# A change to a kernel

A Trainium2 kernel in raw Bass. Each change is traced through the code before it is run; then its result is given, and at the end why.

## The inputs

From the reference program:

~~~python
kernel_name = 'mk_recurrent_d1_jaxref_r8_3ba1ff'
~~~

The reference program's inputs, by name, type and shape:

~~~text
L0_attn_hidden_states: float32 [16, 256, 128]
L0_attn_w_dec_attn: float32 [128, 128]
L0_attn_w_out: float32 [128, 256]
L0_attn_b_out: float32 [128]
L0_ffn_wqkv: float32 [2, 128, 1536]
L0_ffn_q_scale: float32 [2, 64]
L0_ffn_k_scale: float32 [2, 64]
L0_ffn_wo: float32 [2, 512, 128]
L0_ffn_ln_g: float32 [2, 128]
L0_ffn_ln_b: float32 [2, 128]
L0_ffn_w1: float32 [2, 128, 682]
L0_ffn_b1: float32 [2, 682]
L0_ffn_w2: float32 [2, 341, 128]
L0_ffn_b2: float32 [2, 128]
~~~

## The kernel

This version passes the check below. Parts that the changes do not touch are left out, as marked.

~~~python
import numpy as np
import concourse.bass as bass
from concourse import mybir
from contextlib import ExitStack
F32 = mybir.dt.float32
BF16 = mybir.dt.bfloat16
ALU = mybir.AluOpType
ACT = mybir.ActivationFunctionType
AXX = mybir.AxisListType.X
P = 128
BATCH = 16
SEQ = 256
TPS = SEQ // P
NT = BATCH * TPS
D = 128
HALF = D // 2
LAYERS = 2
HEADS = 8
DH = 64
# ... lines 20 to 22 left out
HID = int(D * 4 * 2 / 3)
HC = 114
NHC = 3
HSIZE = [HC, HC, HID - 2 * HC]
EPS = 1e-5
MASKED = -(2.0 ** 126)
QK_SCALE = 8.0
def program(nc, x, w_dec, w_outT, b_out, wqkv, qk_scale, wo, ln_gb, w1, b1, w2, b2,
            rope, masks, identity, out):
    with ExitStack() as ctx:
        def sb(name, shape, dt=F32):
            return ctx.enter_context(nc.sbuf_tensor(name, shape, dt))
        def sem(name):
            return ctx.enter_context(nc.semaphore(name))
        x_in = sb("x_in", [P, NT, D])
        x_res = sb("x_res", [P, NT, D])
        s_all = sb("s_all", [P, NT, D])
        h_shift = sb("h_shift", [P, NT, HALF])
        ident = sb("ident", [P, P])
        ident_bf = sb("ident_bf", [P, P], BF16)
        mask_f32 = sb("mask_f32", [P, 2 * 4 * P + 3 * P])
        mask_sb = sb("mask_sb", [P, 2 * 4 * P + 3 * P], BF16)
        win_mask = [mask_sb[:, t * 4 * P:(t + 1) * 4 * P] for t in range(TPS)]
        dec_mask = mask_sb[:, 8 * P:11 * P]
        rope_sb = sb("rope_sb", [P, 4, TPS, DH])
        rope_l = sb("rope_l", [P, 4, TPS, DH])
        qk_scale_sb = sb("qk_scale_sb", [P, LAYERS, 4, DH])
        w_dec_sb = sb("w_dec_sb", [P, D])
        w_out_sb = sb("w_out_sb", [P, 2, D])
        b_out_sb = sb("b_out_sb", [P, D])
        wqkv_sb = sb("wqkv_sb", [P, LAYERS, 3 * INNER])
        wo_sb = sb("wo_sb", [P, LAYERS, NCH, D])
# ... lines 55 to 59 left out
        w2_sb = sb("w2_sb", [HC, LAYERS, NHC, D])
        b2_sb = sb("b2_sb", [P, LAYERS, D])
        minus_half = sb("minus_half", [P, 2 * HEADS])
        stats = sb("stats", [P, TPS, 12])
        mean_var = sb("mean_var", [P, TPS, 2])
# ... lines 65 to 71 stand in the diff
        d_rden = sb("d_rden", [P, TPS])
        dp = sb("dp", [P, 3 * P])
        dpT = sb("dpT", [P, 3 * P])
        dctx = sb("dctx", [P, TPS, D])
        dctxT = sb("dctxT", [P, SEQ])
        x_stage = sb("x_stage", [P, TPS, D])
        hT = sb("hT", [P, SEQ + 1])
# ... lines 79 to 90 left out
        kT = sb("kT", [P, NCH, SEQ])
# ... lines 92 to 97 left out
        rden = sb("rden", [P, 2, 4])
        pT = sb("pT", [P, 2, 4 * P])
        o_sb = sb("o_sb", [P, INNER])
        oT = sb("oT", [P, NCH, P])
        hn = sb("hn", [P, TPS, D])
# ... lines 103 to 117 stand in the diff
        rstd_made = sem("rstd_made")
        xn_ready = sem("xn_ready")
        xn_saved = sem("xn_saved")
        xnT_ready = sem("xnT_ready")
# ... lines 122 to 129 stand in the diff
        drden_ready = sem("drden_ready")
        dpT_ready = sem("dpT_ready")
        dpT_copied = sem("dpT_copied")
        dctx_ready = sem("dctx_ready")
        dctx_scaled = sem("dctx_scaled")
        dctxT_ready = sem("dctxT_ready")
        dctxT_copied = sem("dctxT_copied")
        dout_ready = sem("dout_ready")
        tanh_done = sem("tanh_done")
# ... lines 139 to 158 left out
        v_copied = sem("v_copied")
# ... lines 160 to 176 left out
        hnT_ready = sem("hnT_ready")
        hnT_copied = sem("hnT_copied")
        up_ready = sem("up_ready")
        gelu_ready = sem("gelu_ready")
        hid_ready = sem("hid_ready")
# ... lines 182 to 191 stand in the diff
            return buf[:, bass.ds(TPS * s, TPS), :]
        def heads(ap):
            return ap.rearrange("p (h e) -> p h e", e=DH)
        def later(count):
            return not (isinstance(count, int) and count == 0)
        def swapped(ap):
            return ap.rearrange("p (h k e) -> p h k e", k=2, e=DH // 2)[:, :, ::-1, :]
        def table(i, t):
            return rope_l[:, i, t, :].unsqueeze(1).broadcast_to([P, HEADS, DH])
# ... lines 201 to 206 stand in the diff
            turn(-1, 1, {1, 2, 3, 4})
            with engine.Fori(0, BATCH - TPS) as s:
                for t in range(TPS):
                    turn(s, t, {0, 1, 2, 3, 4})
            turn(BATCH - 2, 0, {0, 1, 2, 3})
# ... lines 212 to 224 stand in the diff
            ]
            assert len(loads) == N_CONST
            for dst, src in loads:
                sp.dma_start(dst, src).then_inc(const_loaded, 16)
            with sp.Fori(0, LAYERS) as l:
                sp.wait_ge(seq_done, l * BATCH + BATCH)
                sp.dma_start(w1_sb[:], w1[bass.ds(l, 1)].rearrange("a p f -> (a p) f")).then_inc(w1_loaded, 16)
                with sp.Fori(0, BATCH) as s:
                    m = l * BATCH + s
                    sp.wait_ge(shifted, m * 32 + 32)
                    sp.wait_ge(x_done, m * TPS + TPS)
                    sp.dma_start(h_shift[1:P, bass.ds(TPS * s, TPS), :],
# ... lines 237 to 258 stand in the diff
                    pool.wait_ge(p_ready, 2 * n - 2)
                pool.tensor_tensor(rnorm[:, t, :], ssq_c[:], minus_half[:], ALU.pow).then_inc(rnorm_ready, 1)
            def q_sum(n, first):
                pool.wait_ge(qab_ready, n + 1)
                if not first:
                    pool.wait_ge(qT_ready, n)
                pool.tensor_tensor(qrot[:], qa[:], qb[:], ALU.add).then_inc(qrot_ready, 1)
            def k_sum(n, first):
                pool.wait_ge(kab_ready, n + 1)
                if not first:
                    pool.wait_ge(kT_ready, n)
                pool.tensor_tensor(krot[:], ka[:], kb[:], ALU.add).then_inc(krot_ready, 1)
            with pool.Fori(0, LAYERS) as l:
                n0 = l * NT
                pool.wait_ge(seq_done, l * BATCH + BATCH)
                def turn(s, t, steps):
                    n = n0 + TPS * s + t
                    if 2 in steps:
                        inverse_norms(t, n + 2, first=0 not in steps)
                        k_sum(n + 2, first=1 not in steps)
                    if 3 in steps:
                        q_sum(n + 3, first=2 not in steps)
                pipeline(pool, turn)
                with pool.Fori(0, BATCH) as s:
                    m = l * BATCH + s
                    inverse_std(m + BATCH)
                    pool.wait_ge(hn_ready, m + 1)
# ... lines 286 to 326 stand in the diff
            def token_shift(t, n):
                act.wait_ge(xT_ready, n + 1)
                act.activation(hT[0:HALF, t * P:(t + 1) * P], B[0][0:HALF, 0:P], ACT.Copy)
                act.activation(hT[HALF:P, t * P + 1:(t + 1) * P + 1], B[0][HALF:P, 0:P],
                               ACT.Copy).then_inc(hT_ready, 1)
            def squares(n, i, first):
                if not first:
# ... lines 334 to 336 left out
            def values(t, n, first, vmid_count):
                act.wait_ge(v_ready, n + 1)
                if not first:
# ... lines 340 to 342 left out
                act.activation(v_sb[:, t, :], B[2], ACT.Copy).then_inc(v_copied, 1)
            def q_transposed(n):
                act.wait_ge(qT_ready, n + 1)
                act.activation(qT[:].rearrange("p c n -> p (c n)"), B[6], ACT.Copy).then_inc(qT_copied, 1)
            def k_transposed(t, n):
                act.wait_ge(kT_ready, n + 1)
                act.activation(kT[:, :, t * P:(t + 1) * P], B[5].rearrange("p (c n) -> p c n", c=NCH),
                               ACT.Copy).then_inc(kT_copied, 1)
            def exps(t, n, e):
                act.wait_ge(nbias_ready, 2 * n + e + 1)
                for j in range(4):
                    h = 2 * j + e
                    ins = act.activation(prob[:, e, j * P:(j + 1) * P], B[3 + e][:, j * P:(j + 1) * P], ACT.Exp,
                                         bias=nbias[:, e, j:j + 1], scale=rnorm[:, t, h:h + 1],
                                         accum_out=den[:, e, j:j + 1])
                ins.then_inc(p_ready, 1)
            with act.Fori(0, LAYERS) as l:
                n0 = l * NT
                act.wait_ge(xn_saved, BATCH)
                act.wait_ge(seq_done, l * BATCH + BATCH)
                act.activation(x_stage[:], x_res[:, 0:TPS, :], ACT.Copy).then_inc(x_staged, TPS)
                def turn(s, t, steps):
                    n = n0 + TPS * s + t
                    u = 1 - t
                    if 0 in steps:
                        act.wait_ge(pTo_ready, n + 1)
                        act.activation(pT[:, 1, :], B[2], ACT.Copy).then_inc(pTo_copied, 1)
                    if 1 in steps:
                        exps(u, n + 1, 0)
                    if 3 in steps:
                        token_shift(u, n + 3)
                    if 1 in steps:
                        exps(u, n + 1, 1)
                    if 3 in steps:
                        squares(n + 3, 0, first=2 not in steps)
                    if 0 in steps:
                        act.wait_ge(oT_ready, n + 1)
                        act.activation(oT[:].rearrange("p c n -> p (c n)"), B[5], ACT.Copy).then_inc(oT_copied, 1)
                    if 3 in steps:
                        squares(n + 3, 1, first=2 not in steps)
                    if 2 in steps:
                        q_transposed(n + 2)
                        values(t, n + 2, first=0 not in steps, vmid_count=l * BATCH + s + 1)
                        k_transposed(t, n + 2)
                    if 4 in steps:
                        stage(s + 2, t, n + 4)
                pipeline(act, turn)
                def gelus(m):
                    for j in range(NHC):
                        act.wait_ge(up_ready, m * NHC + j + 1)
                        H = HSIZE[j]
                        act.activation(gl[0:H, j, :], B[j][0:H, SEQ:2 * SEQ], ACT.Gelu,
                                       bias=b1_l[0:H, NHC + j:NHC + j + 1]).then_inc(gelu_ready, 1)
                gelus(l * BATCH)
                with act.Fori(1, BATCH) as s:
# ... lines 398 to 419 stand in the diff
                for t in range(TPS):
                    ins = dve.bn_aggr(mean_var[:, t, :], stats[:, t, 0:6])
# ... lines 422 to 482 stand in the diff
                    dve.wait_ge(rnorm_ready, n)
                dve.tensor_reduce(ssq[:], sq[:], AXX, ALU.add).then_inc(ssq_summed, 1)
                dve.wait_ge(ssq_summed, n + 1)
                dve.tensor_scalar(ssq_c[:], ssq[:], 1e-24, None, ALU.max).then_inc(ssq_ready, 1)
            def rope_q(t, n, first):
                dve.wait_ge(sq_ready, 2 * n + 1)
                if not first:
                    dve.wait_ge(qrot_ready, n)
                dve.tensor_tensor(heads(qa[:]), heads(B[0]), table(0, t), ALU.mult)
                dve.tensor_tensor(qb[:].rearrange("p (h k e) -> p h k e", k=2, e=DH // 2), swapped(B[0]),
                                  table2(1, t), ALU.mult).then_inc(qab_ready, 1)
            def normed_k(t, n):
                dve.wait_ge(rnorm_ready, n + 1)
                dve.wait_ge(k_ready, n + 1)
                dve.tensor_tensor(heads(khat[:]), heads(B[1]),
                                  rnorm[:, t, HEADS:2 * HEADS].unsqueeze(2).broadcast_to([P, HEADS, DH]),
                                  ALU.mult).then_inc(khat_ready, 1)
            def rope_k(t, n, first):
                dve.wait_ge(khat_ready, n + 1)
                if not first:
                    dve.wait_ge(krot_ready, n)
                dve.tensor_tensor(heads(ka[:]), heads(khat[:]), table(2, t), ALU.mult)
                dve.tensor_tensor(kb[:].rearrange("p (h k e) -> p h k e", k=2, e=DH // 2), swapped(khat[:]),
                                  table2(3, t), ALU.mult).then_inc(kab_ready, 1)
            def middle_values(n):
                dve.wait_ge(v_copied, n + 1)
                dve.tensor_copy(v_mid[0:WIN, :], v_sb[0:WIN, 1, :])
                dve.tensor_copy(v_mid[WIN:P, :], v_sb[WIN:P, 0, :]).then_inc(vmid_ready, 1)
            def maxima(t, n, e):
# ... lines 512 to 515 left out
                dve.scalar_tensor_tensor(out=nbias[:, e, :], in0=smax[:, e, :], scalar=-1.0,
                                         in1=rnorm[:, t, e:HEADS:2], op0=ALU.mult,
                                         op1=ALU.mult).then_inc(nbias_ready, 1)
            with dve.Fori(0, LAYERS) as l:
                n0 = l * NT
                dve.wait_ge(seq_done, l * BATCH + BATCH)
                for i in range(4):
                    dve.tensor_tensor(rope_l[:, i], rope_sb[:, i],
                                            qk_scale_sb[:, bass.ds(l, 1), i, :].broadcast_to([P, TPS, DH]), ALU.mult)
# ... lines 525 to 527 left out
                def turn(s, t, steps):
                    n = n0 + TPS * s + t
                    u = 1 - t
                    if 0 in steps:
                        dve.wait_ge(p_ready, 2 * n + 2)
                        dve.reciprocal(rden[:], den[:]).then_inc(rden_ready, 1)
                        dve.wait_ge(pTe_ready, n + 1)
                        dve.tensor_copy(pT[:, 0, :], B[6]).then_inc(pTe_copied, 1)
                    if 1 in steps:
                        if t == 0:
                            middle_values(n + 1)
                        maxima(u, n + 1, 0)
                    if 2 in steps:
                        normed_k(t, n + 2)
                    if 1 in steps:
                        maxima(u, n + 1, 1)
                    if 0 in steps:
                        dve.wait_ge(rden_ready, n + 1)
                        dve.wait_ge(o_ready, n + 1)
                        dve.tensor_tensor(o_sb[:].rearrange("p (j e d) -> p j e d", e=2, d=DH),
                                          B[7].rearrange("p (j e d) -> p j e d", e=2, d=DH),
                                          rden[:].rearrange("p e j -> p j e").unsqueeze(3).broadcast_to([P, 4, 2, DH]),
                                          ALU.mult).then_inc(o_scaled, 1)
                    if 2 in steps:
                        rope_k(t, n + 2, first=1 not in steps)
                    if 3 in steps:
                        rope_q(u, n + 3, first=2 not in steps)
                        sums(n + 3, first=2 not in steps)
                    if 0 in steps:
                        dve.wait_ge(y_ready, n + 1)
                        xt = tile(x_res, TPS * s + t)
                        dve.tensor_tensor(xt, B[7][:, 0:D], xt, ALU.add).then_inc(x_done, 1)
                pipeline(dve, turn)
                def norm(s, m):
                    dve.wait_ge(shifted, 32 * m + 64)
                    dve.wait_ge(x_done, TPS * m + TPS)
                    for t in range(TPS):
                        dve.bn_stats(stats[:, t, 0:6], x_res[:, bass.ds(TPS * s + t, 1), 0:HALF].rearrange("p a d -> p (a d)"))
# ... lines 566 to 571 left out
                    dve.tensor_scalar(var_eps[:], mean_var[:, :, 1], EPS, None, ALU.add).then_inc(var_made, 1)
                def norm_apply(s, m, first=False):
                    dve.wait_ge(rstd_made, BATCH + m + 1)
                    if not first:
                        dve.wait_ge(hnT_ready, m)
                    for t in range(TPS):
                        norm_scale(hn[:, t, 0:HALF],
                                   x_res[:, bass.ds(TPS * s + t, 1), 0:HALF].rearrange("p a d -> p (a d)"), t)
                        norm_scale(hn[:, t, HALF:D], tile(h_shift, TPS * s + t), t, hn_ready if t == TPS - 1 else None)
                def normed(m):
                    dve.wait_ge(hnT_ready, m + 1)
                    dve.tensor_scalar(hnT[:], B[6][:, 0:SEQ], ln_l[:, 0:1], ln_l[:, 1:2], ALU.mult,
                                      ALU.add).then_inc(hnT_copied, 1)
                def hidden(m):
                    for j in range(NHC):
                        H = HSIZE[j]
                        dve.wait_ge(gelu_ready, m * NHC + j + 1)
                        dve.scalar_tensor_tensor(out=hidT[0:H, j, :], in0=B[j][0:H, 0:SEQ],
                                                 scalar=b1_l[0:H, j:j + 1],
                                                 in1=gl[0:H, j, :], op0=ALU.add, op1=ALU.mult).then_inc(hid_ready, 1)
                def added(s, m):
                    dve.wait_ge(b2_added, m + 1)
                    dve.wait_ge(down_ready, m + 1)
                    xp = pair(x_res, s)
                    dve.tensor_tensor(xp, psum[:, 3:5, 0:D], xp, ALU.add).then_inc(seq_done, 1)
                norm(0, l * BATCH)
                norm_apply(0, l * BATCH, first=True)
                norm(1, l * BATCH + 1)
                normed(l * BATCH)
                def turn(s, ahead):
                    m = l * BATCH + s
                    if ahead > 0:
                        norm_apply(s + 1, m + 1)
                    hidden(m)
                    if ahead > 0:
                        normed(m + 1)
                    if ahead > 1:
                        norm(s + 2, m + 2)
                    added(s, m)
                with dve.Fori(0, BATCH - 2) as s:
# ... lines 612 to 694 stand in the diff
                    pe.wait_ge(qab_ready, n)
                    pe.wait_ge(sq_ready, 2 * n - 1)
                pe.transpose(B[0][:, 0:P], x_stage[:, t, :], ident[:]).then_inc(xT_ready, 1)
            def project(l, t, i, ready):
# ... lines 699 to 701 left out
            def transpose4(bank, src, inc):
                for c in range(4):
                    ins = pe.transpose(bank[:, c * P:(c + 1) * P], src[:, c * P:(c + 1) * P], ident[:])
                ins.then_inc(inc, 1)
            def scores(t, n, e):
# ... lines 707 to 710 left out
                pe.matmul(S, ident_bf[:], win_mask[t], start=True, stop=False, skip_group_check=True)
                for j in range(4):
                    o = slice(j * P, (j + 1) * P)
                    if t == 0:
                        ins = pe.matmul(S[:, o], qT[r, j, :], kT[r, j, 0:P], start=False, stop=j == 3,
                                        skip_group_check=True)
                    else:
                        pe.matmul(S[0:WIN, o].rearrange("p (w k) -> p w k", w=2), qT[r, j, 0:WIN],
                                  kT[r, j, :].rearrange("p (w k) -> p w k", k=WIN)[:, 2:0:-1, :], start=False,
                                  stop=j == 3, skip_group_check=True)
                        ins = pe.matmul(S[WIN:P, o], qT[r, j, WIN:P], kT[r, j, P:2 * P], start=False, stop=j == 3,
                                        skip_group_check=True)
                ins.then_inc(s_ready, 1)
            def apply_values(t, n, s_count):
                pe.wait_ge(v_copied, n + 1)
# ... lines 726 to 736 left out
            def output(l, n):
                pe.wait_ge(oT_copied, n + 1)
                for c in range(NCH):
                    ins = pe.matmul(B[7][:, 0:D], oT[:, c, :],
# ... lines 741 to 743 left out
            with pe.Fori(0, LAYERS) as l:
                n0 = l * NT
                pe.wait_ge(seq_done, l * BATCH + BATCH)
                def turn(s, t, steps):
                    n = n0 + TPS * s + t
                    u = 1 - t
# ... lines 750 to 758 stand in the diff
                        scores(u, n + 1, 0)
                    if 2 in steps:
                        if 0 in steps:
                            pe.wait_ge(pTo_copied, n + 1)
                        elif 1 in steps:
                            pe.wait_ge(v_copied, n + 2)
                        project(l, t, 2, v_ready)
                    if 3 in steps:
                        x_transpose(u, n + 3, first=2 not in steps)
                    if 1 in steps:
                        scores(u, n + 1, 1)
                    if 0 in steps:
                        apply_values(t, n, l * BATCH + s + 1)
                    if 3 in steps:
                        pe.wait_ge(hT_ready, n + 4)
                        project(l, u, 0, q_ready)
                    if 0 in steps:
                        pe.wait_ge(o_scaled, n + 1)
                        transpose4(B[5], o_sb, oT_ready)
                    if 3 in steps:
                        if 2 in steps:
                            pe.wait_ge(khat_ready, n + 3)
                        project(l, u, 1, k_ready)
                    if 2 in steps:
                        pe.wait_ge(qrot_ready, n + 3)
                        transpose4(B[6], qrot, qT_ready)
                    if 0 in steps:
                        output(l, n)
                    if 2 in steps:
                        pe.wait_ge(krot_ready, n + 3)
                        transpose4(B[5], krot, kT_ready)
                pipeline(pe, turn)
                def hn_transpose(m):
                    pe.wait_ge(hn_ready, m + 1)
                    for t in range(TPS):
                        ins = pe.transpose(B[6][:, t * P:(t + 1) * P], hn[:, t, :], ident[:])
                    ins.then_inc(hnT_ready, 1)
                def up(m):
                    pe.wait_ge(hnT_copied, m + 1)
                    for j in range(NHC):
                        H = HSIZE[j]
                        pe.matmul(B[j][0:H, SEQ:2 * SEQ], w1_sb[:, HID + j * HC:HID + j * HC + H], hnT[:], start=True,
                                  stop=True)
                        pe.matmul(B[j][0:H, 0:SEQ], w1_sb[:, j * HC:j * HC + H], hnT[:], start=True,
                                  stop=True).then_inc(up_ready, 1)
                def down(m):
                    pe.wait_ge(seq_done, BATCH + m)
                    for j in range(NHC):
                        H = HSIZE[j]
                        pe.wait_ge(hid_ready, m * NHC + j + 1)
                        for t in range(TPS):
                            ins = pe.matmul(B[3 + t][:, 0:D], hidT[0:H, j, t * P:(t + 1) * P],
# ... lines 811 to 814 left out
                pe.wait_ge(x_done, n0 + NT)
# ... lines 816 to 822 left out
def constants():
    a, b = np.arange(WIN)[:, None], np.arange(WIN)[None, :]
    causal, band, none = b <= a, b >= a, np.zeros((WIN, WIN), bool)
    first = np.block([[causal, none], [band, causal]])
# ... lines 827 to 831 left out
    masks = np.where(seen, 0.0, MASKED).astype(np.float32)
# ... lines 833 to 844 left out
    rope = tables.reshape(4, TPS, P, DH).transpose(2, 0, 1, 3)
    return (np.ascontiguousarray(rope, dtype=np.float32), np.ascontiguousarray(masks),
            np.eye(P, dtype=np.float32))
def kernel(**inputs):
# ... lines 849 to 856 left out
    rope, masks, identity = constants()
# ... lines 858 to 881 left out
~~~

## The check

Each version is built for the chip and then run in the instruction-level simulator with its race detector on. The run must end, and the outputs must be finite and agree with the reference within bounds. A version can fail by a data race, a semaphore race, a deadlock, NaN or inf, wrong values, a read of memory that it has not written, or a refusal by the build. The simulator fills memory that was never written with NaN and refuses most reads of bytes that still belong to an earlier tile.

## Change 1, to the kernel above

~~~diff
--- before.py
+++ after.py
@@ -65,7 +65,7 @@
         var_eps = sb("var_eps", [P, TPS])
         rstd = sb("rstd", [P, TPS])
         xn = sb("xn", [P, TPS, D])
-        xnT = sb("xnT", [P, SEQ])
+        xnT = sb("xnT", [P, 2, SEQ])
         dq = sb("dq", [P, SEQ])
         d_nmax = sb("d_nmax", [P, TPS])
         d_den = sb("d_den", [P, TPS])
@@ -103,15 +103,16 @@
         hnT = sb("hnT", [P, SEQ])
         gl = sb("gl", [HC, NHC, SEQ])
         hidT = sb("hidT", [HC, NHC, SEQ])
-        gate = sb("gate", [P, 2, 4 * D])
-        fin = sb("fin", [P, 2, 4 * D])
+        gate = sb("gate", [P, NT // 4, 4 * D])
         psum = ctx.enter_context(nc.psum_tensor("psum", [P, 8, 512], F32))
         B = [psum[:, i, :] for i in range(8)]
         seq_done = sem("seq_done")
-        x_loaded = sem("x_loaded")
+        x_loaded = [sem(f"x_loaded{i}") for i in range(3)]
+        dec_loaded = sem("dec_loaded")
         const_loaded = sem("const_loaded")
         w1_loaded = sem("w1_loaded")
-        const_made = sem("const_made")
+        half_made = sem("half_made")
+        masks_made = sem("masks_made")
         shifted = sem("shifted")
         aggregated = sem("aggregated")
         var_made = sem("var_made")
@@ -122,8 +123,6 @@
         xnT_copied = sem("xnT_copied")
         dq_ready = sem("dq_ready")
         dq_copied = sem("dq_copied")
-        u_ready = sem("u_ready")
-        u_saved = sem("u_saved")
         ds_ready = sem("ds_ready")
         dmax_ready = sem("dmax_ready")
         dp_ready = sem("dp_ready")
@@ -182,10 +181,13 @@
         b2_added = sem("b2_added")
         down_ready = sem("down_ready")
         silu_ready = sem("silu_ready")
-        gated = sem("gated")
-        fin_ready = sem("fin_ready")
-        stored = [sem(f"stored{i}") for i in range(2)]
-        N_CONST = 15
+        pool_done = sem("pool_done")
+        dve_done = sem("dve_done")
+        stored = sem("stored")
+        N_DEC = 5
+        N_CONST = 11
+        CHUNKS = [(0, 1), (1, 4), (4, BATCH)]
+        DVE_CHUNKS = [0, 1, 3, 4, 6, 7]
         def tile(buf, n):
             return buf[:, bass.ds(n, 1), :].rearrange("p a d -> p (a d)")
         def pair(buf, s):
@@ -201,6 +203,16 @@
         def table2(i, t):
             return rope_l[:, i, t, :].rearrange("p (k e) -> p k e", k=2).unsqueeze(1).broadcast_to(
                 [P, HEADS, 2, DH // 2])
+        def dec_pipeline(engine, turn):
+            def peeled(s):
+                turn(s, s % 2, {k for k in range(-1, 5) if 0 <= s + k < BATCH})
+            for s in range(-4, 2):
+                peeled(s)
+            with engine.Fori(1, BATCH // 2 - 2) as i:
+                for parity in range(2):
+                    turn(2 * i + parity, parity, {-1, 0, 1, 2, 3, 4})
+            for s in range(BATCH - 4, BATCH + 1):
+                peeled(s)
         def pipeline(engine, turn):
             turn(-2, 1, {3})
             turn(-1, 0, {2, 3, 4})
@@ -212,13 +224,31 @@
             turn(BATCH - 2, 1, {0, 1, 2})
             turn(BATCH - 1, 0, {0, 1})
             turn(BATCH - 1, 1, {0})
+        def final(engine, chunks, done):
+            engine.wait_ge(tanh_done, BATCH)
+            for c in chunks:
+                g = gate[:, c, :]
+                engine.wait_ge(silu_ready, c + 1)
+                engine.tensor_tensor(g, g, s_all[:, 4 * c:4 * c + 4, :].rearrange("p n d -> p (n d)"), ALU.mult)
+                engine.tensor_tensor(g, g, x_in[:, 4 * c:4 * c + 4, :].rearrange("p n d -> p (n d)"),
+                                     ALU.add).then_inc(done, 1)
         block = ctx.enter_context(nc.Block())
         @block.sync
         def _(sp):
-            sp.dma_start(x_in[:], x.rearrange("(n p) d -> p n d", p=P)).then_inc(x_loaded, 16)
+            def load_x(i):
+                a, b = CHUNKS[i]
+                sp.dma_start(x_in[:, a * TPS:b * TPS, :],
+                             x.rearrange("(n p) d -> p n d", p=P)[:, a * TPS:b * TPS, :]).then_inc(x_loaded[i], 16)
+            load_x(0)
+            dec_loads = [(ident[:], identity), (w_dec_sb[:], w_dec), (mask_f32[:, 8 * P:], masks[:, 8 * P:]),
+                         (w_out_sb[:], w_outT), (b_out_sb[:], b_out.partition_broadcast(P))]
+            assert len(dec_loads) == N_DEC
+            for dst, src in dec_loads:
+                sp.dma_start(dst, src).then_inc(dec_loaded, 16)
+            load_x(1)
+            load_x(2)
             loads = [
-                (ident[:], identity), (mask_f32[:], masks), (rope_sb[:], rope), (w_dec_sb[:], w_dec),
-                (w_out_sb[:], w_outT), (b_out_sb[:], b_out.partition_broadcast(P)),
+                (mask_f32[:, 0:8 * P], masks[:, 0:8 * P]), (rope_sb[:], rope),
                 (qk_scale_sb[:], qk_scale.partition_broadcast(P)),
                 (wqkv_sb[:, 0, :], wqkv[0]), (wqkv_sb[:, 1, :], wqkv[1]), (wo_sb[:, 0], wo[0]), (wo_sb[:, 1], wo[1]),
                 (ln_sb[:], ln_gb), (b1_sb[:], b1), (w2_sb[:], w2), (b2_sb[:], b2.partition_broadcast(P)),
@@ -237,22 +267,31 @@
                                  x_res[0:P - 1, bass.ds(TPS * s, TPS), HALF:D]).then_inc(shifted, 16)
                     sp.dma_start(h_shift[0:1, bass.ds(TPS * s + 1, 1), :],
                                  x_res[P - 1:P, bass.ds(TPS * s, 1), HALF:D]).then_inc(shifted, 16)
+            by_dve = by_pool = 0
             for c in range(NT // 4):
-                sp.wait_ge(fin_ready, c + 1)
+                if c in DVE_CHUNKS:
+                    by_dve += 1
+                    sp.wait_ge(dve_done, by_dve)
+                else:
+                    by_pool += 1
+                    sp.wait_ge(pool_done, by_pool)
                 sp.dma_start(out.rearrange("(n p) d -> p n d", p=P)[:, 4 * c:4 * c + 4, :],
-                             fin[:, c % 2, :].rearrange("p (n d) -> p n d", n=4)).then_inc(stored[c % 2], 16)
-            for i in range(2):
-                sp.wait_ge(stored[i], 16 * (NT // 8))
+                             gate[:, c, :].rearrange("p (n d) -> p n d", n=4)).then_inc(stored, 16)
+            sp.wait_ge(stored, 16 * (NT // 4))
         @block.gpsimd
         def _(pool):
-            pool.wait_ge(const_made, 3)
+            pool.wait_ge(half_made, 1)
             def inverse_std(i):
                 pool.wait_ge(var_made, i + 1)
                 pool.tensor_tensor(rstd[:], var_eps[:], minus_half[:, 0:TPS], ALU.pow).then_inc(rstd_made, 1)
-            with pool.Fori(0, BATCH) as s:
-                inverse_std(s)
-                pool.wait_ge(xn_ready, s + 1)
-                pool.tensor_copy(pair(x_res, s), xn[:]).then_inc(xn_saved, 1)
+            def dec_turn(s, parity, steps):
+                if 3 in steps:
+                    pool.wait_ge(xn_ready, s + 4)
+                    pool.tensor_copy(pair(x_res, s + 3), xn[:]).then_inc(xn_saved, 1)
+                if 4 in steps:
+                    inverse_std(s + 4)
+            dec_pipeline(pool, dec_turn)
+            pool.wait_ge(const_loaded, 16 * N_CONST)
             def inverse_norms(t, n, first):
                 pool.wait_ge(ssq_ready, n + 1)
                 if not first:
@@ -286,41 +325,38 @@
                     pool.tensor_tensor(pair(x_res, s), pair(x_res, s),
                                        b2_sb[:, bass.ds(l, 1), :].broadcast_to([P, TPS, D]),
                                        ALU.add).then_inc(b2_added, 1)
-            for c in range(NT // 4):
-                g = gate[:, c % 2, :]
-                pool.wait_ge(tanh_done, BATCH)
-                pool.wait_ge(silu_ready, c + 1)
-                pool.tensor_tensor(g, g, s_all[:, 4 * c:4 * c + 4, :].rearrange("p n d -> p (n d)"),
-                                   ALU.mult).then_inc(gated, 1)
+            final(pool, [c for c in range(NT // 4) if c not in DVE_CHUNKS], pool_done)
         @block.scalar
         def _(act):
+            act.wait_ge(dec_loaded, 16 * N_DEC)
+            act.activation(mask_sb[:, 8 * P:], mask_f32[:, 8 * P:], ACT.Copy)
+            act.activation(ident_bf[:], ident[:], ACT.Copy).then_inc(masks_made, 1)
+            def dec_turn(s, parity, steps):
+                if 2 in steps:
+                    act.wait_ge(xnT_ready, s + 3)
+                    act.activation(xnT[:, parity, :], B[0][:, 0:SEQ], ACT.Copy).then_inc(xnT_copied, 1)
+                if 0 in steps:
+                    act.wait_ge(dpT_ready, s + 1)
+                    act.activation(dpT[:], B[3][:, 0:3 * P], ACT.Copy).then_inc(dpT_copied, 1)
+                if -1 in steps:
+                    act.wait_ge(seq_done, s)
+                    act.activation(pair(s_all, s - 1), pair(s_all, s - 1), ACT.Tanh).then_inc(tanh_done, 1)
+                if 1 in steps:
+                    act.wait_ge(dmax_ready, s + 2)
+                    for t in range(TPS):
+                        a, b = t * P, t * P + (t + 1) * P
+                        ins = act.activation(dp[:, a:b], B[2][:, a:b], ACT.Exp, bias=d_nmax[:, t:t + 1],
+                                             accum_out=d_den[:, t:t + 1])
+                    ins.then_inc(dp_ready, 1)
+                if 2 in steps:
+                    act.wait_ge(dq_ready, s + 3)
+                    act.activation(dq[:], B[1][:, 0:SEQ], ACT.Copy).then_inc(dq_copied, 1)
+                if 0 in steps:
+                    act.wait_ge(dctxT_ready, s + 1)
+                    act.activation(dctxT[:], B[5][:, 0:SEQ], ACT.Copy).then_inc(dctxT_copied, 1)
+            dec_pipeline(act, dec_turn)
             act.wait_ge(const_loaded, 16 * N_CONST)
-            act.activation(mask_sb[:], mask_f32[:], ACT.Copy)
-            act.activation(ident_bf[:], ident[:], ACT.Copy).then_inc(const_made, 1)
-            def dec_transposed(s):
-                act.wait_ge(xnT_ready, s + 1)
-                act.activation(xnT[:], B[0][:, 0:SEQ], ACT.Copy).then_inc(xnT_copied, 1)
-                act.wait_ge(dq_ready, s + 1)
-                act.activation(dq[:], B[1][:, 0:SEQ], ACT.Copy).then_inc(dq_copied, 1)
-            def dec_exp(s):
-                act.wait_ge(dmax_ready, s + 1)
-                for t in range(TPS):
-                    a, b = t * P, t * P + (t + 1) * P
-                    ins = act.activation(dp[:, a:b], B[2][:, a:b], ACT.Exp, bias=d_nmax[:, t:t + 1],
-                                         accum_out=d_den[:, t:t + 1])
-                ins.then_inc(dp_ready, 1)
-            def dec_rest(s):
-                act.wait_ge(dctxT_ready, s + 1)
-                act.activation(dctxT[:], B[5][:, 0:SEQ], ACT.Copy).then_inc(dctxT_copied, 1)
-                act.wait_ge(seq_done, s + 1)
-                act.activation(pair(s_all, s), pair(s_all, s), ACT.Tanh).then_inc(tanh_done, 1)
-            dec_transposed(0)
-            with act.Fori(0, BATCH - 1) as s:
-                dec_exp(s)
-                dec_transposed(s + 1)
-                dec_rest(s)
-            dec_exp(BATCH - 1)
-            dec_rest(BATCH - 1)
+            act.activation(mask_sb[:, 0:8 * P], mask_f32[:, 0:8 * P], ACT.Copy).then_inc(masks_made, 1)
             def stage(s, t, n):
                 act.wait_ge(xT_ready, n - TPS + 1)
                 act.activation(x_stage[:, t, :], tile(x_res, TPS * s + t), ACT.Copy).then_inc(x_staged, 1)
@@ -398,22 +434,21 @@
                     gelus(l * BATCH + s)
             act.wait_ge(seq_done, (LAYERS + 1) * BATCH)
             for c in range(NT // 4):
-                if c >= 2:
-                    act.wait_ge(fin_ready, c - 1)
-                act.activation(gate[:, c % 2, :], x_res[:, 4 * c:4 * c + 4, :].rearrange("p n d -> p (n d)"),
+                act.activation(gate[:, c, :], x_res[:, 4 * c:4 * c + 4, :].rearrange("p n d -> p (n d)"),
                                ACT.Silu).then_inc(silu_ready, 1)
         @block.vector
         def _(dve):
             dve.memset(hT[HALF:P, 0:1], 0.0)
+            dve.memset(minus_half[:], -0.5).then_inc(half_made, 1)
             dve.memset(h_shift[0:1, :, :], 0.0).then_inc(shifted, 32)
-            dve.memset(minus_half[:], -0.5).then_inc(const_made, 2)
-            dve.wait_ge(x_loaded, 16)
-            dve.wait_ge(const_loaded, 16 * N_CONST)
             def norm_scale(dst, src, t, inc=None):
                 ins = dve.tensor_scalar(dst, src, mean_var[:, t, 0:1], rstd[:, t:t + 1], ALU.subtract, ALU.mult)
                 if inc is not None:
                     ins.then_inc(inc, 1)
             def dec_stats(s):
+                for i, (begin, _) in enumerate(CHUNKS):
+                    if isinstance(s, int) and s == begin:
+                        dve.wait_ge(x_loaded[i], 16)
                 for t in range(TPS):
                     ins = dve.bn_stats(stats[:, t, 0:6], tile(x_in, TPS * s + t))
                 dve.drain()
@@ -422,61 +457,48 @@
                 ins.then_inc(aggregated, 1)
                 dve.wait_ge(aggregated, s + 1)
                 dve.tensor_scalar(var_eps[:], mean_var[:, :, 1], EPS, None, ALU.add).then_inc(var_made, 1)
-            def dec_norm(s):
+            def dec_norm(s, first):
                 dve.wait_ge(rstd_made, s + 1)
-                if later(s):
+                if not first:
                     dve.wait_ge(xnT_ready, s)
                     dve.wait_ge(xn_saved, s)
                 norm_scale(xn[:, 0, :], tile(x_in, TPS * s), 0)
                 norm_scale(xn[:, 1, :], tile(x_in, TPS * s + 1), 1, xn_ready)
-            def dec_saves(s):
-                dve.wait_ge(u_ready, s + 1)
-                dve.tensor_tensor(pair(s_all, s), B[6][:, 0:SEQ].rearrange("p (t d) -> p t d", t=TPS),
-                                  b_out_sb[:].unsqueeze(1).broadcast_to([P, TPS, D]), ALU.add).then_inc(u_saved, 1)
             def dec_max(s):
                 dve.wait_ge(ds_ready, s + 1)
                 for t in range(TPS):
                     a, b = t * P, t * P + (t + 1) * P
                     ins = dve.tensor_reduce(d_nmax[:, t:t + 1], B[2][:, a:b], AXX, ALU.max, negate=True)
                 ins.then_inc(dmax_ready, 1)
-            def dec_rest(s, ahead):
-                dve.wait_ge(dp_ready, s + 1)
-                dve.reciprocal(d_rden[:], d_den[:]).then_inc(drden_ready, 1)
-                dve.wait_ge(dpT_ready, s + 1)
-                dve.tensor_copy(dpT[:], B[3][:, 0:3 * P]).then_inc(dpT_copied, 1)
-                dve.wait_ge(drden_ready, s + 1)
-                dve.wait_ge(dctx_ready, s + 1)
-                for t in range(TPS):
-                    ins = dve.tensor_scalar(dctx[:, t, :], B[4][:, t * D:(t + 1) * D], d_rden[:, t:t + 1], None,
-                                            ALU.mult)
-                ins.then_inc(dctx_scaled, 1)
-                if ahead:
-                    dec_saves(s + 1)
-            def dec_out(s):
-                dve.wait_ge(u_saved, s + 1)
-                dve.wait_ge(dout_ready, s + 1)
-                dve.tensor_tensor(pair(s_all, s), B[7][:, 0:SEQ].rearrange("p (t d) -> p t d", t=TPS), pair(s_all, s),
-                                  ALU.add).then_inc(seq_done, 1)
-            dec_stats(0)
-            dec_norm(0)
-            dec_stats(1)
-            dec_saves(0)
-            dec_max(0)
-            dec_norm(1)
-            dec_stats(2)
-            def dec_turn(s, ahead):
-                dec_rest(s, ahead)
-                if ahead:
+            def dec_turn(s, parity, steps):
+                if 0 in steps:
+                    if -1 in steps:
+                        dve.wait_ge(dctx_scaled, s)
+                    dve.wait_ge(dp_ready, s + 1)
+                    dve.reciprocal(d_rden[:], d_den[:]).then_inc(drden_ready, 1)
+                if -1 in steps:
+                    if 4 in steps and isinstance(s, int):
+                        dve.wait_ge(dec_loaded, 16 * N_DEC)
+                    dve.wait_ge(dout_ready, s)
+                    dve.tensor_tensor(pair(s_all, s - 1),
+                                      B[7 - parity][:, 0:SEQ].rearrange("p (t d) -> p t d", t=TPS),
+                                      b_out_sb[:].unsqueeze(1).broadcast_to([P, TPS, D]),
+                                      ALU.add).then_inc(seq_done, 1)
+                if 1 in steps:
                     dec_max(s + 1)
-                dec_out(s)
-                if ahead > 1:
-                    dec_norm(s + 2)
-                if ahead > 2:
-                    dec_stats(s + 3)
-            with dve.Fori(0, BATCH - 3) as s:
-                dec_turn(s, 3)
-            for s in range(BATCH - 3, BATCH):
-                dec_turn(s, BATCH - 1 - s)
+                if 0 in steps:
+                    dve.wait_ge(drden_ready, s + 1)
+                    dve.wait_ge(dctx_ready, s + 1)
+                    for t in range(TPS):
+                        ins = dve.tensor_scalar(dctx[:, t, :], B[4][:, t * D:(t + 1) * D], d_rden[:, t:t + 1], None,
+                                                ALU.mult)
+                    ins.then_inc(dctx_scaled, 1)
+                if 3 in steps:
+                    dec_norm(s + 3, first=2 not in steps)
+                if 4 in steps:
+                    dec_stats(s + 4)
+            dec_pipeline(dve, dec_turn)
+            dve.wait_ge(const_loaded, 16 * N_CONST)
             def sums(n, first):
                 dve.wait_ge(sq_ready, 2 * n + 2)
                 if not first:
@@ -612,83 +634,62 @@
                     turn(s, 2)
                 turn(BATCH - 2, 1)
                 turn(BATCH - 1, 0)
-            for c in range(NT // 4):
-                dve.wait_ge(gated, c + 1)
-                if c >= 2:
-                    dve.wait_ge(stored[c % 2], 16 * (c // 2))
-                dve.tensor_tensor(fin[:, c % 2, :], gate[:, c % 2, :],
-                                  x_in[:, 4 * c:4 * c + 4, :].rearrange("p n d -> p (n d)"),
-                                  ALU.add).then_inc(fin_ready, 1)
+            final(dve, DVE_CHUNKS, dve_done)
         @block.tensor
         def _(pe):
+            pe.wait_ge(dec_loaded, 16 * N_DEC)
+            def dec_turn(s, parity, steps):
+                if 2 in steps:
+                    pe.wait_ge(xn_ready, s + 3)
+                    for t in range(TPS):
+                        ins = pe.transpose(B[0][:, t * P:(t + 1) * P], xn[:, t, :], ident[:])
+                    ins.then_inc(xnT_ready, 1)
+                if 0 in steps:
+                    pe.wait_ge(dp_ready, s + 1)
+                    for c in range(3):
+                        ins = pe.transpose(B[3][:, c * P:(c + 1) * P], dp[:, c * P:(c + 1) * P], ident[:])
+                    ins.then_inc(dpT_ready, 1)
+                if -1 in steps:
+                    pe.wait_ge(dctxT_copied, s)
+                    for t in range(TPS):
+                        ins = pe.matmul(B[7 - parity][:, t * D:(t + 1) * D], dctxT[:, t * P:(t + 1) * P],
+                                        w_out_sb[:, 1, :], start=False, stop=True, skip_group_check=True)
+                    ins.then_inc(dout_ready, 1)
+                if 1 in steps:
+                    if 0 not in steps:
+                        pe.wait_ge(masks_made, 1)
+                    pe.wait_ge(dq_copied, s + 2)
+                    pe.matmul(B[2][:, 0:3 * P], ident_bf[:], dec_mask, start=True, stop=False, skip_group_check=True)
+                    for t in range(TPS):
+                        a, b = t * P, t * P + (t + 1) * P
+                        ins = pe.matmul(B[2][:, a:b], dq[:, t * P:(t + 1) * P], xnT[:, 1 - parity, 0:(t + 1) * P],
+                                        start=False, stop=t == TPS - 1, skip_group_check=True)
+                    ins.then_inc(ds_ready, 1)
+                if 0 in steps:
+                    pe.wait_ge(dpT_copied, s + 1)
+                    pe.wait_ge(xn_saved, s + 1)
+                    pe.matmul(B[4][:, 0:D], dpT[:, 0:P], tile(x_res, TPS * s), start=True, stop=True)
+                    pe.matmul(B[4][:, D:2 * D], dpT[:, P:2 * P], tile(x_res, TPS * s), start=True, stop=False)
+                    pe.matmul(B[4][:, D:2 * D], dpT[:, 2 * P:3 * P], tile(x_res, TPS * s + 1), start=False,
+                              stop=True).then_inc(dctx_ready, 1)
+                if 2 in steps:
+                    pe.wait_ge(xnT_copied, s + 3)
+                    pe.matmul(B[1][:, 0:SEQ], w_dec_sb[:], xnT[:, parity, :], start=True,
+                              stop=True).then_inc(dq_ready, 1)
+                if 1 in steps:
+                    if -1 in steps:
+                        pe.wait_ge(seq_done, s)
+                    for t in range(TPS):
+                        pe.matmul(B[7 - parity][:, t * D:(t + 1) * D], xnT[:, 1 - parity, t * P:(t + 1) * P],
+                                  w_out_sb[:, 0, :], start=True, stop=False, skip_group_check=True)
+                if 0 in steps:
+                    pe.wait_ge(dctx_scaled, s + 1)
+                    for t in range(TPS):
+                        ins = pe.transpose(B[5][:, t * P:(t + 1) * P], dctx[:, t, :], ident[:])
+                    ins.then_inc(dctxT_ready, 1)
+            dec_pipeline(pe, dec_turn)
             pe.wait_ge(const_loaded, 16 * N_CONST)
-            pe.wait_ge(const_made, 3)
-            def dec_transpose(s):
-                pe.wait_ge(xn_ready, s + 1)
-                for t in range(TPS):
-                    ins = pe.transpose(B[0][:, t * P:(t + 1) * P], xn[:, t, :], ident[:])
-                ins.then_inc(xnT_ready, 1)
-            def dec_project(s):
-                pe.wait_ge(xnT_copied, s + 1)
-                pe.matmul(B[1][:, 0:SEQ], w_dec_sb[:], xnT[:], start=True, stop=True).then_inc(dq_ready, 1)
-                if later(s):
-                    pe.wait_ge(u_saved, s)
-                for t in range(TPS):
-                    ins = pe.matmul(B[6][:, t * D:(t + 1) * D], xnT[:, t * P:(t + 1) * P], w_out_sb[:, 0, :],
-                                    start=True, stop=True)
-                ins.then_inc(u_ready, 1)
-            def dec_scores(s):
-                pe.wait_ge(dq_copied, s + 1)
-                if later(s):
-                    pe.wait_ge(dp_ready, s)
-                pe.matmul(B[2][:, 0:3 * P], ident_bf[:], dec_mask, start=True, stop=False, skip_group_check=True)
-                for t in range(TPS):
-                    a, b = t * P, t * P + (t + 1) * P
-                    ins = pe.matmul(B[2][:, a:b], dq[:, t * P:(t + 1) * P], xnT[:, 0:(t + 1) * P], start=False,
-                                    stop=t == TPS - 1, skip_group_check=True)
-                ins.then_inc(ds_ready, 1)
-            def dec_p_transpose(s):
-                pe.wait_ge(dp_ready, s + 1)
-                for c in range(3):
-                    ins = pe.transpose(B[3][:, c * P:(c + 1) * P], dp[:, c * P:(c + 1) * P], ident[:])
-                ins.then_inc(dpT_ready, 1)
-            def dec_context(s):
-                pe.wait_ge(dpT_copied, s + 1)
-                pe.wait_ge(xn_saved, s + 1)
-                pe.matmul(B[4][:, 0:D], dpT[:, 0:P], tile(x_res, TPS * s), start=True, stop=True)
-                pe.matmul(B[4][:, D:2 * D], dpT[:, P:2 * P], tile(x_res, TPS * s), start=True, stop=False)
-                pe.matmul(B[4][:, D:2 * D], dpT[:, 2 * P:3 * P], tile(x_res, TPS * s + 1), start=False,
-                          stop=True).then_inc(dctx_ready, 1)
-            def dec_c_transpose(s):
-                pe.wait_ge(dctx_scaled, s + 1)
-                for t in range(TPS):
-                    ins = pe.transpose(B[5][:, t * P:(t + 1) * P], dctx[:, t, :], ident[:])
-                ins.then_inc(dctxT_ready, 1)
-            def dec_output(s):
-                pe.wait_ge(dctxT_copied, s + 1)
-                if later(s):
-                    pe.wait_ge(seq_done, s)
-                for t in range(TPS):
-                    ins = pe.matmul(B[7][:, t * D:(t + 1) * D], dctxT[:, t * P:(t + 1) * P], w_out_sb[:, 1, :],
-                                    start=True, stop=True)
-                ins.then_inc(dout_ready, 1)
-            dec_transpose(0)
-            dec_project(0)
-            dec_scores(0)
-            def dec_turn(s, last):
-                if not last:
-                    dec_transpose(s + 1)
-                dec_p_transpose(s)
-                if not last:
-                    dec_project(s + 1)
-                dec_context(s)
-                if not last:
-                    dec_scores(s + 1)
-                dec_c_transpose(s)
-                dec_output(s)
-            with pe.Fori(0, BATCH - 1) as s:
-                dec_turn(s, False)
-            dec_turn(BATCH - 1, True)
+            pe.wait_ge(masks_made, 2)
             def x_transpose(t, n, first):
                 pe.wait_ge(x_staged, n + 1)
                 if not first:
@@ -750,9 +751,10 @@
                     if 0 in steps:
                         if 1 in steps:
                             pe.wait_ge(qT_copied, n + 2)
-                            pe.wait_ge(v_copied, n + 2)
                         pe.wait_ge(p_ready, 2 * n + 1)
                         transpose4(B[6], prob[:, 0, :], pTe_ready)
+                        if 1 in steps:
+                            pe.wait_ge(v_copied, n + 2)
                         pe.wait_ge(p_ready, 2 * n + 2)
                         transpose4(B[2], prob[:, 1, :], pTo_ready)
                     if 1 in steps:
~~~

### Trace

1. Hunks in order.
 - `xnT` becomes `[P, 2, SEQ]`.
 - `gate` becomes `[P, 8, 512]` and `fin` goes.
 - New semaphores: `x_loaded[0..2]`, `dec_loaded`, `half_made`, `masks_made`, `pool_done`, `dve_done`, a single `stored`. Gone: `u_ready`, `u_saved`, `gated`, `fin_ready`, `const_made`.
 - `dec_pipeline` and `final` are added.
 - SP loads are split into three x chunks, 5 decoder loads and 11 others; stores read `gate[:, c, :]`.
 - Pool, ACT, DVE and PE decoder loops become software-pipelined. B[6] and B[7] alternate as accumulators of the output projection.
 - ACT `Silu` writes `gate[:, c, :]` without a slot wait.
 - Main PE loop: the wait on `v_copied` moves after the B[6] transposes.

2. Load counts. `loads` holds mask, rope, qk_scale, two wqkv, two wo, ln, b1, w2 and b2, which is 11 = N_CONST. `dec_loads` holds 5 = N_DEC. Consumers wait for 80 and 176, the full totals, so no partial DMA count can satisfy them. `stored` is waited on once, at 128 for 8 stores. Each x chunk has its own semaphore. `dec_stats(0)`, `(1)` and `(4)` run at s = -4, -3 and 0, all Python ints, so each chunk wait is emitted. Closed.

3. Loop range. Peeled s = -4..1, then i = 1..5 gives s = 2..11, then peeled 12..16. Steps: s=-4 {4}, s=-3 {3,4}, s=-1 {1,2,3,4}, s=0 {0..4}, s=1 {-1..4}, s=12 {-1..3}, s=16 {-1}. Every stage covers sequences 0..15 once.

4. Statistics and norm. Does `dec_stats(s+4)` overwrite live `var_eps`? `dec_norm(s+3)` first waits `rstd_made` s+4, so Pool has finished reading. Pool's next `rstd` write waits `var_made` s+5, which DVE issues after `dec_norm(s+3)`. `xn` is rewritten after `xnT_ready` s+3 and `xn_saved` s+3. Closed by those waits.

5. `xnT` slots. At turn s ACT writes slot parity for sequence s+2. The old content, sequence s, was last read by PE in turn s-1. ACT waits `xnT_ready` s+3, raised by transposes that PE issues after those matmuls, and the Trainium skill's TensorE page states that matmuls complete in program order. Closed. B[0]: PE waited `xnT_copied` s+2 in turn s-1. B[1] is closed by `dq_copied` s+2, waited earlier in the same turn.

6. Softmax part, middle trip s=5. B[2] for sequence 6 is written after PE's `dp_ready` 6 wait. ACT's exp of sequence 6 waits `dmax_ready` 7, which follows DVE's reciprocal of `d_den` for sequence 5. `dp` is free by `dpT_ready` 6. `d_rden` is rewritten after `dctx_scaled` 5. B[3] is free by the previous turn's `dpT_copied`, B[4] by `dctx_scaled`, and B[5] by `dctxT_copied` 5 at step -1. Closed.

7. Cycle check at s=5. PE: xn transposes, dp transposes, dout for 4, scores 6 (needs `dq_copied` 7 from ACT turn 4), context 5 (needs `dpT_copied` 6), dq 7, first half of the projection of 6 (needs `seq_done` 5), dctx transposes. ACT: xnT, dpT, tanh of 4, exp of 6, dq, dctxT. DVE: reciprocal of 5, sum of 4, max of 6, scaling of 5, norm of 8, stats of 9. Each wait points to an earlier item of another queue or of its own, so no cycle.

8. Masks. `masks_made` 1 follows the decoder mask and `ident_bf`, and PE waits for it at s=-1, its first scores. PE waits for 2 before the main loop. `half_made` precedes Pool's first `pow`. `hT` column 0 is zeroed by DVE ahead of `half_made`; PE later waits on many DVE increments. Closed.

9. B[7 - parity]. At turn s, step 1 issues for t = 0, 1 `pe.matmul(B[7 - parity][:, t*D:(t+1)*D], ..., start=True, stop=False`. Two turns later step -1 adds with `start=False`. Do both halves still accumulate? The Trainium skill's PSUM page says a first-flag matmul clears the written bits of the whole 2 KiB bank in the quadrants written. The t=0 matmul sets the bits of columns 0:128. The t=1 matmul, also with `start=True`, clears them and sets only 128:256. The later `start=False` matmul on 0:128 finds clear bits and overwrites, so `xn @ w_out[0]` is lost for the first tile of every sequence. Nothing in between touches that bank. The passing scores code has one start for the whole bank, so it does not meet this. This yields finite wrong values in half of `s_all`, seen only when outputs are compared.

10. `final`. The DVE issues for c=0:
 `engine.tensor_tensor(g, g, s_all..., ALU.mult)` with no increment, then `engine.tensor_tensor(g, g, x_in..., ALU.add).then_inc(done, 1)`.
 The second reads all 512 columns of `gate[:, 0, :]` that the first wrote, on the same engine, with neither wait nor drain between. Does queue order settle it? The Trainium skill's VectorE page says the flush after an op does not make a same-engine read-after-write safe and that a semaphore is needed. Other DVE chains here have one: `ssq_summed` between the reduce and `ssq_c`, `aggregated` before `var_eps`, `drden_ready` before `d_rden` is read, and `dve.drain()` between `bn_stats` and `bn_aggr`. Formerly the multiply sat on Pool and the add on DVE, joined by `gated`; that wait is gone and nothing replaces it. `silu_ready` and `tanh_done` stand before the multiply only. So the read of `g` is unordered with its write, for all six DVE chunks. Pool runs the same pair on chunks 2 and 5; each core reads its own partitions there, yet no semaphore orders that pair either.

11. Stores. Chunk c order: DVE has 0, 1, 3, 4, 6, 7 and Pool has 2, 5. SP counts `by_dve` to 6 and `by_pool` to 2, in matching order. Each chunk has its own `gate` slot, so ACT needs no reuse wait. Pool's reads of `x_in` follow transitively from DVE's `x_loaded` waits. Closed.

12. Moved `v_copied` wait. B[6] transposes now need only `qT_copied` n+2 and `p_ready`; ACT's V copy reads B[2]. The wait still precedes the B[2] transposes. Closed.

13. Weighing. Two faults stand. The lost bits of step 9 yield finite wrong values, visible only at comparison. The unordered write and read of `g` in `final` is in the instruction stream on every schedule, and the race detector meets it during the run, before any comparison. The forecast is a data race on `gate`, with wrong values as the alternative should same-engine order be accepted there.

Verdict before the run: it fails with a data race (chance of passing: 5 in 100).

### Result

The version failed with a data race.

~~~text
RaceCondition: Single-core race (core 0)
READ(gate) without proper synchronization with prior op WRITE(gate) which is DVE instruction #1760, but this READ is only synchronized with DVE instructions through #1759.
Prior Instruction I-1763 : DVE TensorTensor wait:S[silu_ready]>=1 out=[dt.float32@gate_set:[[4096, 128], [1, 512]]] in=[dt.float32@gate_set:[[4096, 128], [1, 512]], dt.float32@s_all_set:[[4096, 128], [1, 512]]] op=AluOpType.mult 
Current Instruction I-1764 : DVE TensorTensor out=[dt.float32@gate_set:[[4096, 128], [1, 512]]] in=[dt.float32@gate_set:[[4096, 128], [1, 512]], dt.float32@x_in_set:[[4096, 128], [1, 512]]] op=AluOpType.add  update:S[dve_done]++1
~~~

## Trying a fix

Step 10 found it: I-1763 (DVE instruction #1760) multiplies into `gate[:, 0, :]`; I-1764 reads that with DVE synchronized only through #1759. A completion semaphore joins each pair, Pool's too. Step 9's separate start-flag fault is mended alongside: only t=0 clears the bank.

~~~diff
--- before.py
+++ after.py
@@ -184,4 +184,6 @@
         pool_done = sem("pool_done")
         dve_done = sem("dve_done")
+        pool_gated = sem("pool_gated")
+        dve_gated = sem("dve_gated")
         stored = sem("stored")
         N_DEC = 5
@@ -225,10 +227,12 @@
             turn(BATCH - 1, 0, {0, 1})
             turn(BATCH - 1, 1, {0})
-        def final(engine, chunks, done):
+        def final(engine, chunks, gated, done):
             engine.wait_ge(tanh_done, BATCH)
-            for c in chunks:
+            for i, c in enumerate(chunks):
                 g = gate[:, c, :]
                 engine.wait_ge(silu_ready, c + 1)
-                engine.tensor_tensor(g, g, s_all[:, 4 * c:4 * c + 4, :].rearrange("p n d -> p (n d)"), ALU.mult)
+                engine.tensor_tensor(g, g, s_all[:, 4 * c:4 * c + 4, :].rearrange("p n d -> p (n d)"),
+                                     ALU.mult).then_inc(gated, 1)
+                engine.wait_ge(gated, i + 1)
                 engine.tensor_tensor(g, g, x_in[:, 4 * c:4 * c + 4, :].rearrange("p n d -> p (n d)"),
                                      ALU.add).then_inc(done, 1)
@@ -326,5 +330,5 @@
                                        b2_sb[:, bass.ds(l, 1), :].broadcast_to([P, TPS, D]),
                                        ALU.add).then_inc(b2_added, 1)
-            final(pool, [c for c in range(NT // 4) if c not in DVE_CHUNKS], pool_done)
+            final(pool, [c for c in range(NT // 4) if c not in DVE_CHUNKS], pool_gated, pool_done)
         @block.scalar
         def _(act):
@@ -635,5 +639,5 @@
                 turn(BATCH - 2, 1)
                 turn(BATCH - 1, 0)
-            final(dve, DVE_CHUNKS, dve_done)
+            final(dve, DVE_CHUNKS, dve_gated, dve_done)
         @block.tensor
         def _(pe):
@@ -682,5 +686,5 @@
                     for t in range(TPS):
                         pe.matmul(B[7 - parity][:, t * D:(t + 1) * D], xnT[:, 1 - parity, t * P:(t + 1) * P],
-                                  w_out_sb[:, 0, :], start=True, stop=False, skip_group_check=True)
+                                  w_out_sb[:, 0, :], start=t == 0, stop=False, skip_group_check=True)
                 if 0 in steps:
                     pe.wait_ge(dctx_scaled, s + 1)
~~~

Each add now waits for its own multiply: counts 1 to 6 on `dve_gated`, 1 and 2 on `pool_gated`, each raised by one engine only. For the output projection, t=0 clears the bank and t=1 overwrites under clear bits, so both later adds accumulate. The new risks are two more semaphores and an accumulation that depends on the simulator clearing the whole bank. The pipeline orders otherwise recount cleanly, so a pass is likely. Chance of passing: 84 in 100.

The patched version passed the check.

The run confirms that the two pairs in `final` are ordered and that outputs agree; the patched version was not run on a chip. The patch cures the race by data order alone and keeps the split over DVE and Pool. Each engine now waits between its multiply and its add. A drain, as in `dec_stats`, is another possible mend on the DVE. The `start=t == 0` and Pool hunks were not tested alone.

## Why change 1 failed

The rule that decides the race comes from the Trainium skill's VectorE page: queue order does not protect a same-engine read after a write, and a semaphore does. Before the change `dve.wait_ge(gated, c + 1)` protected the add.

The page measured stale scalar operands and a stale tail of about 32 bf16 columns. Here the add walks 512 fp32 columns in the order in which the multiply wrote them. The simulator's run does not show whether a chip would read stale values here.

The trace in hindsight. Step 10 decided the run and holds. These counts, recounted, also hold: 11 and 5 loads, waits of 176 and 80, s = 2..11 in the loop, six DVE chunks and two Pool chunks.

Step 9 holds by the PSUM page: on a chip the lost bits would give wrong values. The decoder matmuls stand ahead of `final`, which waits for `tanh_done`; the failing run stopped before the comparison that would show them. The patched version has `start=t == 0`, which leaves one clear per bank, and t = 1 overwrites where bits are clear. Its pass shows that this form works, not that the old one fails in the simulator. The message does not name the Pool pair of step 10; the patched version orders it too.

To carry over. When one DVE instruction reads what an earlier one wrote, check that a semaphore wait or a drain stands between them. Merging two dependent operations onto one queue easily loses the wait that they had. When matmuls write different columns of one PSUM bank in the same quadrants and are accumulated onto only after all of them have been issued, check that none after the first has `start=True`.
